# A change to a kernel

A Trainium2 kernel in raw Bass. Each change is traced through the code before it is run; then its result is given, and at the end why.

## The inputs

From the reference program:

~~~python
kernel_name = 'mk_xattn_ffn_d2_seqx_r4_fc6c06'
~~~

The reference program's inputs, by name, type and shape:

~~~text
x: float32 [128, 128, 256]
ctx_1024: float32 [128, 128, 256]
mask_1x1xSxS2_ik1: int32 [1, 1, 128, 128]
L0_xattn_w_q: float32 [256, 256]
L0_xattn_b_q: float32 [256]
L0_xattn_w_k: float32 [256, 256]
L0_xattn_b_k: float32 [256]
L0_xattn_w_v: float32 [256, 256]
L0_xattn_b_v: float32 [256]
L0_xattn_w_o: float32 [256, 256]
L0_xattn_b_o: float32 [256]
L0_ffn_Wg: float32 [256, 8]
L0_ffn_bg: float32 [8]
L0_ffn_W1: float32 [8, 256, 1024]
L0_ffn_b1: float32 [8, 1024]
L0_ffn_W2: float32 [8, 1024, 256]
L0_ffn_b2: float32 [8, 256]
L1_xattn_Wv: float32 [16, 16]
L1_xattn_Wk: float32 [16, 16]
L1_xattn_Wq: float32 [16, 16]
L1_xattn_Wo: float32 [256, 256]
L1_xattn_bo: float32 [256]
L1_ffn_W_fc: float32 [1024, 256]
L1_ffn_W_proj: float32 [256, 1024]
~~~

## The kernel

This version passes the check below. Parts that the changes do not touch are left out, as marked.

~~~python
from contextlib import ExitStack
import numpy as np
import concourse.bass as bass
from concourse import mybir
F32 = mybir.dt.float32
F16 = mybir.dt.float16
BF16 = mybir.dt.bfloat16
I32 = mybir.dt.int32
U32 = mybir.dt.uint32
ALU = mybir.AluOpType
ACT = mybir.ActivationFunctionType
AX = mybir.AxisListType
P = 128
S = 128
D = 256
KB = D // P
HEADS = 16
DK = D // HEADS
PAIR = 2
QB = HEADS // 2
EXP = 8
HID = 1024
HB = HID // P
EPS = 1e-5
LN_X, CTX_X, W_X, QK_X, Y_X, H_X = 10, 6, 8, 6, 6, 6
PARTS = 3
CHUNKS = 4
# ... lines 28 to 33 stand in the diff
def p2(e):
    return float(2.0 ** e)
class Unit:
    def __init__(self, base, off):
        self.base, self.off = base, off
        self.slot, self.slot4 = off % 2, off % 4
        self.static = isinstance(base, int)
        self.no = base * LOOP + off
        self.turn = base * (LOOP // 2) + off // 2
    def back(self, lag):
        return Unit(self.base, self.off - lag)
    def of(self, buffers):
        return buffers[self.no % len(buffers)]
class Sig:
    def __init__(self, sem, per=1):
        self.sem, self.per = sem, per
    def wait(self, eng, unit, k=None):
        k = self.per if k is None else k
        v = unit.no * self.per + k
        if unit.static and v <= 0:
            return
        eng.wait_ge(self.sem, v)
class DmaSig:
    def __init__(self, sems, n=1):
        self.sems, self.n = sems, n
    def inc(self, dma, unit):
        dma.then_inc(self.sems[unit.slot], 16)
    def wait(self, eng, unit):
        if unit.static and unit.no < 0:
            return
# ... lines 64 to 74 stand in the diff
        self.at = {u[0]: i for i, u in enumerate(users)}
    def wait(self, eng, name, unit):
        n = self.at[name]
        step = unit.off + self.users[n][1]
        for m in range(n - 1, n - 1 - 8 * len(self.users), -1):
            _, lag, freed, k = self.users[m % len(self.users)]
            before = Unit(unit.base, step + m // len(self.users) - lag)
            if unit.static and not 0 <= before.off < self.count:
                continue
            freed.wait(eng, before, k)
            return
class Kit:
    def __init__(self, nc, ctx, stage, whole=None):
        self.nc, self.ctx, self.stage, self.whole, self.sems = nc, ctx, stage, whole or self, []
    def sb(self, name, shape, dt):
        return self.ctx.enter_context(self.nc.sbuf_tensor(f"{self.stage}_{name}", shape, dt))
    def ps(self, name, banks=1):
        return self.ctx.enter_context(self.nc.psum_tensor(f"{self.stage}_{name}", [P, 512 * banks], F32))
    def sem(self, name):
        self.whole.sems.append(self.nc.alloc_semaphore(name=f"{self.stage}_{name}"))
        return self.whole.sems[-1]
    def end_phase(self):
        self.nc.clear_and_free_semaphores(self.sems)
        self.nc.all_engine_barrier()
    def sig(self, name, per=1):
        return Sig(self.sem(name), per)
    def dsig(self, name, n=1):
        return DmaSig([self.sem(f"{name}_a"), self.sem(f"{name}_b")], n)
def three_passes(eng, out, l_hi, l_lo, r_hi, r_lo, start, stop):
    eng.matmul(out, l_hi, r_hi, start=start, stop=False)
    eng.matmul(out, l_hi, r_lo, start=False, stop=False)
    return eng.matmul(out, l_lo, r_hi, start=False, stop=stop)
# ... lines 107 to 141 left out
        out[name] = tuple(k.sb(f"{name}_{x}", [P, n_in // P, n_out], F16) for x in ("hi", "lo"))
# ... lines 143 to 147 left out
    bank = [kk.ps(f"prep_ps{i}") for i in range(2)]
    for name, w, tr in mats:
        r, n = w.shape
        hi, lo = out[name]
# ... lines 152 to 168 left out
    s_ld, s_t, s_hi, s_lo, s_row, s_clear = (kk.sem(f"prep_{x}") for x in ("ld", "t", "hi", "lo", "row", "clear"))
    def jobs():
        for n, (blocks, hi, lo) in enumerate(turned):
            yield bank[n % 2][:, 0:len(blocks) * P], hi, lo, n + 1
        for src, hi, lo in plain + biases:
            yield src, hi, lo, 0
    count = len(turned) + len(plain) + len(biases)
    def sync(sp):
        for to, src in loads:
            sp.dma_start(to, src).then_inc(s_ld, 16)
# ... lines 179 to 192 left out
    def tensor(pe):
        pe.wait_ge(c["s_ident"], c["ident_ready"])
        pe.wait_ge(s_ld, 16 * len(loads))
        for n, (blocks, hi, lo) in enumerate(turned):
            if n >= 2:
                pe.wait_ge(s_lo, n - 1)
            for j, x in enumerate(blocks):
                m = pe.transpose(bank[n % 2][:, j * P:(j + 1) * P], x, c["ident"][:, :])
            m.then_inc(s_t, 1)
    def scalar(act):
        act.wait_ge(s_ld, 16 * len(loads))
        for src, hi, lo, t in jobs():
            if t:
                act.wait_ge(s_t, t)
            act.activation(hi, src, ACT.Copy, scale=p2(W_X)).then_inc(s_hi, 1)
    def vector(v):
        v.wait_ge(s_ld, 16 * len(loads))
        for n, (src, hi, lo, t) in enumerate(jobs()):
            v.wait_ge(s_hi, n + 1)
            v.scalar_tensor_tensor(out=lo, in0=src, scalar=p2(W_X), in1=hi, op0=ALU.mult,
                                   op1=ALU.subtract).then_inc(s_lo, 1)
# ... lines 214 to 217 left out
    hi, lo = kk.sb("bv_hi", [P, KB, P], F16), kk.sb("bv_lo", [P, KB, P], F16)
    bank = kk.ps("bv_ps")
    s_ld, s_v, s_pe = (kk.sem(f"bv_{x}") for x in ("ld", "v", "pe"))
    def sync(sp):
        sp.dma_start(column[:, :, :], io["L0_xattn_b_v"].rearrange("o (b p) -> p b o", p=P),
                     allow_slow_non_contiguous=True).then_inc(s_ld, 16)
        sp.dma_start(given[:, :], io["L0_xattn_b_o"].to_broadcast([P, D])).then_inc(s_ld, 16)
    def tensor(pe):
        s_lo, count = ready
        pe.wait_ge(s_lo, count)
        pe.wait_ge(s_v, 3)
        for kb in range(KB):
            m = three_passes(pe, bank[:, 0:D], hi[:, kb, :], lo[:, kb, :], w["wo"][0][:, kb, :], w["wo"][1][:, kb, :],
                             kb == 0, kb == KB - 1)
        m.then_inc(s_pe, 1)
# ... lines 233 to 244 left out
class Norm:
    def __init__(self, k, name, c, ticks_v, ticks_g, valid, products=2):
# ... lines 247 to 250 left out
        self.st = [k.sb(f"{name}_st{i}", [P, PAIR, 6], F32) for i in range(2)]
# ... lines 252 to 294 left out
    def apply_act(self, act, u, x):
        s = u.slot
        self.s_nb.wait(act, u)
        for a in range(PAIR):
            act.activation(self.xn[s][:, a, :], x[:, a, :], ACT.Identity, bias=self.nb[s][:, a:a + 1],
                           scale=self.rs[s][:, a:a + 1]).then_inc(self.s_xn.sem, 1)
    def split_rows(self, g, u, to, s_high, done):
# ... lines 302 to 307 left out
        g.tensor_tensor(to[:, :, 1, :], self.xn[s][:, :, :], to[:, :, 0, :], ALU.subtract).then_inc(done.sem, 1)
    def apply(self, g, u, x):
# ... lines 310 to 312 left out
        for a in range(PAIR):
            g.tensor_scalar(self.xn[s][:, a, :], x[:, a, :], self.mv[s][:, a, 0:1],
                            self.rs[s][:, a:a + 1], ALU.subtract, ALU.mult).then_inc(self.s_xn.sem, 1)
def transpose_pair(pe, bank, x, ident):
    for kb in range(KB):
        for a in range(PAIR):
            at = (kb * PAIR + a) * P
            m = pe.transpose(bank[:, at:at + P], x[:, a, kb * P:(kb + 1) * P], ident)
# ... lines 321 to 323 left out
def rows_out(sp, dst, rows):
    return sp.dma_start(dst.rearrange("(a s) n -> s a n", a=PAIR), rows.rearrange("p a w d -> p a (w d)"))
def columns_in(sp, to, src):
# ... lines 327 to 333 stand in the diff
    NX = 10
    HB2 = 2 * CH
    exp_scale = p2(-2 * QK_X) * (DK ** -0.5 if first else D ** -0.5)
    x_in, x_out, h_out = (io["x"], io["x1"], io["h"]) if first else (io["x2"], io["x3"], io["h3"])
    with ExitStack() as ctx:
        k = Kit(nc, ctx, f"{k0.stage}_loop", k0.whole)
        two = lambda name, shape, dt: [k.sb(f"{name}{i}", shape, dt) for i in range(2)]
        four = lambda name, shape, dt: [k.sb(f"{name}{i}", shape, dt) for i in range(4)]
# ... lines 342 to 349 stand in the diff
        mx = two("mx", [P, PAIR, HEADS], F32)
        nm = two("nm", [P, PAIR, HEADS], F32)
        m3 = two("m3", [P, PAIR, P], F16)
        mT = two("mT", [P, PAIR, S], F16)
        pt = (two if first else four)("pt", [P, HB2, S], F32)
        cut_by = () if first else CUT_BY_MIN + CUT_BY_PRODUCT
# ... lines 356 to 364 left out
        ring3 = [k.ps(f"ring{i}") for i in range(3)]
        score_bank = k.ps("score", 2)
        score_t_bank = k.ps("scoreT", 2)
        av_bank = k.ps("av")
# ... lines 369 to 373 left out
        d_x, d_c, d_xt = k.dsig("d_x"), k.dsig("d_c"), k.dsig("d_xt")
        d_q, d_k, d_x1, d_h = k.dsig("d_q"), k.dsig("d_k"), k.dsig("d_x1"), k.dsig("d_h")
        d_m, d_mp = k.dsig("d_m"), k.dsig("d_mp", 2)
        d_stq, d_stk = k.dsig("d_stq", 6), k.dsig("d_stk", 6 if first else 2)
        d_ct = k.dsig("d_ct")
        g = lambda name, per=1: k.sig(name, per)
        s_tx, s_tc, s_xh, s_xl, s_ch, s_cl = g("s_tx"), g("s_tc"), g("s_xh"), g("s_xl"), g("s_ch"), g("s_cl")
        s_q, s_k, s_v, s_qh, s_ql, s_kh, s_kl, s_ve = (g(n) for n in "s_q s_k s_v s_qh s_ql s_kh s_kl s_vev".split())
        s_s, s_mx, s_st, s_e, s_av = (g(n, NP) for n in "s_s s_mx s_st s_e s_av".split())
        s_ye, s_yt, s_rec, s_yn = (g(n, PAIR) for n in "s_ye s_yt s_rec s_yn".split())
# ... lines 384 to 387 left out
        s_late = k.sem("s_late")
        if first:
            plan = [(3, "t_x"), (8, "t_y"), (3, "q"), (7, "y0"), (2, "t_c"), (3, "k"), (5, "t_max"), (3, "v"),
                    (7, "y1"), (8, "o")]
            shared = (("t_x", "y0", "y1"), ("t_y", "t_c", "t_max", "v"), ("q", "k", "o"))
        else:
            plan = [(8, "t_y"), (4, "t_max"), (1, "q"), (7, "y1"), (6, "y0"), (8, "o")]
            shared = ((), ("t_max", "q", "o"), ("t_y", "y1", "y0"))
        read = {"y0": (s_yn, 1), "y1": (s_yn, 2), "t_y": (s_yl, 1), "o": (s_x1, 1), "t_max": (s_mte, 1),
                "t_x": (s_xl, 1), "q": (s_ql, 1), "k": (s_kl, 1), "v": (s_ve, 1),
                "t_c": (s_cl, 1)}
        ring, bank_of = {}, {}
        for i, products in enumerate(shared):
# ... lines 401 to 406 stand in the diff
        def cut(eng, n):
            with_min = n in CUT_BY_MIN
            def go(u):
                if with_min:
                    s_e.wait(eng, u, n + 1)
                else:
                    s_x[n].wait(eng, u)
                keep, op = (w["keep_min"], ALU.min) if with_min else (w["keep"], ALU.mult)
                p_n = pt[n][:, :, :]
                eng.tensor_tensor(p_n, p_n, keep[:, :].unsqueeze(1).to_broadcast([P, HB2, S]), op).then_inc(s_cut[n].sem, 1)
# ... lines 417 to 422 left out
        with nc.Block() as block:
            @block.sync
            def _(sp):
                def load_x(u):
                    ln0.s_xn.wait(sp, u.back(2))
                    s_x1.wait(sp, u.back(NX))
                    d_x.inc(sp.dma_start(u.of(xin)[:, :, :], xv[u.no]), u)
                def load_xT(u):
                    s_q.wait(sp, u.back(2))
# ... lines 432 to 483 left out
                def stack_k(u):
                    if u.static and u.no < len(kS):
                        sp.wait_ge(s_fill, len(m3) + 2 * (u.no + 1))
# ... lines 487 to 501 left out
                def place_max(u):
                    d_m.wait(sp, u)
                    for hh in range(2):
                        src = md[u.slot].rearrange("(i h b) n -> h i b n", i=PARTS, h=2)[hh]
                        at = 64 * hh + 3 * DK
                        d_mp.inc(sp.dma_start(qS[u.slot4][at:at + PARTS, :, :], src), u)
                if first:
                    tasks = [(5, place_max), (3, stack_k), (2, store_q), (9, store_x1), (0, load_x), (4, store_ct),
                             (4, store_max), (9, store_h), (0, load_c), (2, store_k), (2, stack_q)]
# ... lines 511 to 525 stand in the diff
                    p.memset(t, value).then_inc(s_fill, 1)
                    p.wait_ge(s_fill, n)
                for n, t in enumerate(m3):
                    fill(t[:, :, :], 0.0, n + 1)
                def fill_k(i):
                    for n, at in enumerate((32, 96), len(m3) + 2 * i + 1):
# ... lines 532 to 535 left out
                def maxima(u):
                    s = u.slot
                    s_mx.wait(p, u)
# ... lines 539 to 542 left out
                    def then(ins):
                        n[0] += 1
                        ins.then_inc(s_m3.sem, 1)
                        if n[0] < s_m3.per:
                            s_m3.wait(p, u, n[0])
                            settle(p, ticks_g)
# ... lines 549 to 554 left out
                def ctx_as_v(u):
                    d_c.wait(p, u)
                    s_av.wait(p, u.back(4))
# ... lines 558 to 567 left out
                def bias_x(u):
# ... lines 569 to 571 left out
                    p.tensor_tensor(x, x, w["bo_b"][:, :].unsqueeze(1).to_broadcast([P, PAIR, D]),
                                    ALU.add).then_inc(s_xb.sem, 1)
# ... lines 574 to 576 left out
                def rows1(u):
                    d_h.wait(p, u.back(2))
                    ln1.split_rows(p, u, hr[u.slot], s_hrh, s_hr)
                if first:
# ... lines 581 to 587 stand in the diff
                def free(name, u):
                    bank_of[name].wait(pe, name, u)
                def t_x(u):
# ... lines 591 to 654 left out
                    def go(u):
                        s_mx.wait(pe, u, n)
                        for hh in range(2):
                            pe.matmul(score_bank[:, hh * 512:(hh + 1) * 512], c["identb"][:, :], w["mask"][:, :], start=True,
                                      stop=False, skip_group_check=True)
# ... lines 660 to 683 left out
                    def go(u):
                        s_e.wait(pe, u, n)
                        for hh in range(2):
                            pe.matmul(score_t_bank[:, hh * 512:(hh + 1) * 512], c["identb"][:, :], w["maskT"][:, :],
                                      start=True, stop=False, skip_group_check=True)
# ... lines 689 to 710 left out
                def y_rows(a):
                    def go(u):
                        s_ye.wait(pe, u, a + 1)
                        free(f"y{a}", u)
                        for ch in range(CHUNKS):
                            at = slice(ch * P, (ch + 1) * P)
                            m = pe.transpose(ring[f"y{a}"][:, at], yE[u.slot][:, a, at], ident)
                        m.then_inc(s_yt.sem, 1)
# ... lines 719 to 729 left out
                if first:
                    tasks = [(3, make["t_x"]), (8, make["t_y"]), (7, av(2)), (5, score(3)), (7, score_t(3)),
# ... lines 732 to 735 left out
                else:
                    tasks = [(6, av(0)), (3, score(0)), (8, make["t_y"]), (5, mask_score_t(0)), (4, make["t_max"]),
                             (5, score_t(0)), (3, mask_score(1)), (6, av(1)), (3, score(1)), (5, score_t(1)),
# ... lines 739 to 745 stand in the diff
                    def go(u):
                        after.wait(act, u)
                        for f, ago in freed:
                            f.wait(act, u.back(ago))
                        act.activation(slot_of(dst, u)[:, 0, :, :], v4(src), ACT.Copy, scale=scale).then_inc(done.sem, 1)
# ... lines 751 to 754 left out
                def hi_q(u):
                    s_q.wait(act, u)
                    d_q.wait(act, u.back(2))
                    act.activation(qk[u.slot][:, 0, :, :], v4(ring["q"][:, :]), ACT.Copy,
                                   scale=p2(QK_X - LN_X - W_X)).then_inc(s_qh.sem, 1)
                def hi_k(u):
                    s_k.wait(act, u)
                    d_k.wait(act, u.back(2))
                    act.activation(qk[u.slot][:, 2, :, :], v4(ring["k"][:, :]), ACT.Copy,
                                   scale=p2(QK_X - CTX_X - W_X)).then_inc(s_kh.sem, 1)
                def copy_v(u):
                    s_v.wait(act, u)
                    s_av.wait(act, u.back(4))
                    act.activation(vx[u.slot4][:, :, :, 0:DK],
                                   ring["v"][:, :].rearrange("p (a h d) -> p a h d", a=PAIR, d=DK), ACT.Copy,
                                   scale=p2(-CTX_X - W_X)).then_inc(s_ve.sem, 1)
# ... lines 771 to 775 left out
                def expo(n):
                    def go(u):
                        s_st.wait(act, u, n + 1)
                        s_av.wait(act, u, n + 1 - len(pt))
                        if n in cut_by and n in CUT_BY_PRODUCT:
                            act.activation(pt[n][:, :, :], score_t_bank[:, :].rearrange("p (j n) -> p j n", j=HB2),
                                           ACT.Relu, scale=-exp_scale).then_inc(s_e.sem, 1)
                            return
                        act.activation(pt[n % len(pt)][:, :, :], score_t_bank[:, :].rearrange("p (j n) -> p j n", j=HB2),
                                       ACT.Exp, scale=exp_scale).then_inc(s_e.sem, 1)
                    return go
                def expo_under(n):
                    def go(u):
                        s_e.wait(act, u, n + 1)
                        act.activation(pt[n][:, :, :], pt[n][:, :, :], ACT.Exp, scale=-1.0).then_inc(s_x[n].sem, 1)
                    return go
                def copy_y(a):
                    def go(u):
                        s_av.wait(act, u, 2 * (a + 1))
                        s_yt.wait(act, u.back(2), a + 1)
                        act.activation(yE[u.slot][:, a, :], av_bank[:, :], ACT.Copy).then_inc(s_ye.sem, 1)
                    return go
# ... lines 798 to 800 left out
                if first:
                    tasks = [(5, copy_y(0)), (1, hi_x), (6, hi_y), (5, expo(3)), (1, hi_q), (0, hi_c), (5, copy_y(1)),
                             (4, expo(0)), (3, copy_max), (1, hi_k), (4, expo(1)), (4, expo(2)), (1, copy_v),
                             (7, norm1)]
# ... lines 805 to 811 stand in the diff
                    v.memset(t[:, :, :, DK:2 * DK], 1.0).then_inc(s_ones, 1)
                def lo_part(done, src, dst, w0, after, freed, scale):
                    def go(u):
                        after.wait(v, u)
                        for f, ago in freed:
                            f.wait(v, u.back(ago))
                        v.scalar_tensor_tensor(out=slot_of(dst, u)[:, w0 + 1, :, :], in0=v4(src), scalar=scale,
                                               in1=slot_of(dst, u)[:, w0, :, :], op0=ALU.mult,
                                               op1=ALU.subtract).then_inc(done.sem, 1)
# ... lines 821 to 826 left out
                def norm0_stats(u):
                    d_x.wait(v, u)
                    ln0.stats(v, u, u.of(xin))
                def add_x(u):
# ... lines 831 to 833 left out
                    else:
                        d_x.wait(v, u)
                    d_x1.wait(v, u.back(2))
# ... lines 837 to 844 left out
                def row_max(n):
                    a, g4 = n // 2, n % 2
                    def go(u):
                        s_s.wait(v, u, n + 1)
                        if n == 0:
                            s_m3.wait(v, u.back(2))
                        to = mx[u.slot][:, a, :].rearrange("p (h g j) -> p h g j", h=2, g=2)[:, :, g4, :]
                        v.tensor_reduce(to, score_bank[:, :].rearrange("p (h j n) -> p h j n", h=2, j=CH), AX.X,
                                        ALU.max).then_inc(s_mx.sem, 1)
                    return go
                def norm_y(a):
                    def go(u):
# ... lines 857 to 862 left out
                        v.tensor_tensor(yn[u.slot][:, a, :].rearrange("p (b hh d) -> p hh b d", hh=2, d=DK),
                                        y[:, :, 0:DK].rearrange("p (hh b) d -> p hh b d", hh=2),
                                        r.to_broadcast([P, 2, QB, DK]), ALU.mult).then_inc(s_yn.sem, 1)
                    return go
                if first:
                    tasks = [(7, norm_y(0)), (3, lo_k), (4, row_max(0)), (7, norm_y(1)), (4, row_max(1)), (8, add_x),
                             (4, row_max(2)), (2, lo_x), (4, row_max(3)), (7, lo_y), (2, lo_q), (1, norm0_stats),
                             (1, lo_c), (8, norm1_stats)]
                else:
# ... lines 872 to 878 stand in the diff
        out = bank[:, a * EXP:(a + 1) * EXP]
        at = slice(a * S, (a + 1) * S)
        for kb in range(KB):
            three_passes(pe, out, hT[:, 0, kb, at], hT[:, 1, kb, at], hi[:, kb, :], lo[:, kb, :], kb == 0, False)
        m = pe.matmul(out, c["ones10"][:, 0:S], w["bg"][:, :], start=False, stop=True)
    return m
def late_views(region):
    part = [region[:, i * HID:(i + 1) * HID].bitcast(F16) for i in range(4)]
    wf = tuple(t.rearrange("p (b n) -> p b n", b=KB) for t in part[0:2])
    wp = tuple(t.rearrange("p (b n) -> p b n", b=HB) for t in part[2:4])
    return {"wf": wf, "wp": wp}
def late_pieces(io):
    pieces = []
    for name, to in (("L1_ffn_W_fc", "wfr"), ("L1_ffn_W_proj", "wpr")):
        rows, cols = io[name].shape
# ... lines 894 to 924 left out
    more = [kk.sb(f"expert_raw{i}", [P, HID], F32) for i in range(4)]
# ... lines 926 to 933 left out
    bank = kk.ps("b1_ps")
    s_ld = s_first + [kk.sem(f"expert_ld{i}") for i in range(len(more))]
    s_hi, s_lo, s_b, s_t, s_i = (kk.sem(f"expert_{x}") for x in ("hi", "lo", "b", "t", "i"))
# ... lines 937 to 951 left out
    def tensor(pe):
        pe.wait_ge(s_h, 16)
        gate_products(pe, gate_bank, late, c, h0).then_inc(s_gp, 1)
        pe.wait_ge(s_b, 16)
        pe.transpose(bank[:, 0:EXP * HB], b1r[:, :], c["ident"][0:EXP * HB, 0:EXP * HB]).then_inc(s_t, 1)
# ... lines 957 to 960 left out
    def low(v, some):
        for i in some:
            hi, lo = jobs[i]
            v.wait_ge(s_hi, i + 1)
            v.scalar_tensor_tensor(out=lo, in0=view(i), scalar=p2(W_X), in1=hi, op0=ALU.mult,
                                   op1=ALU.subtract).then_inc(s_lo, 1)
# ... lines 967 to 978 left out
        idx, units = w["idx"], listed.shape[1]
# ... lines 980 to 986 left out
    at = idx[0:1, bass.ds(row, 1), cols].rearrange("p o n -> p (o n)")
    _, values = nc.values_load_multi_w_load_instructions(at, engines=[eng.engine], min_val=0, max_val=EXP - 1,
                                                         skip_runtime_bounds_check_because="VectorE has clamped them")
    return values
def experts(nc, k0, c, w, late, io, n_seq, spare):
    units = n_seq // PAIR
    NC = PAIR * 2 * 2
    with ExitStack() as ctx:
        k = Kit(nc, ctx, f"{k0.stage}_loop", k0.whole)
        two = lambda name, shape, dt: [k.sb(f"{name}{i}", shape, dt) for i in range(2)]
        hT = two("moe_h", [P, 2, KB, PAIR * S], F16)
# ... lines 998 to 1010 left out
        NB = 3
        hid_bank = [k.ps(f"hid{i}") for i in range(NB)]
        def hid(u, n):
            return hid_bank[(u.no * NC + n) % NB]
        y_bank = [[k.ps(f"moe_y{a}{ex}") for ex in range(2)] for a in range(PAIR)]
# ... lines 1016 to 1020 left out
        d_h, d_x, d_o, d_xr = k.dsig("m_h"), k.dsig("m_x"), k.dsig("m_o"), k.dsig("m_xr")
# ... lines 1022 to 1024 left out
        s_m1, s_ge, s_hi, s_lo, s_m2 = (k.sig(f"m_{n}", NC) for n in "m1 ge hi lo m2".split())
# ... lines 1026 to 1037 left out
                def load(u):
                    s_m1.wait(sp, u.back(2))
                    d_h.inc(columns_in(sp, hT[u.slot][:, :, :, :], io["h"][u.no]), u)
                    if u.no == 0:
                        sp.dma_start(w["b2"], io["L0_ffn_b2"].rearrange("(o e) d -> o (e d)", o=1).to_broadcast([P, EXP * D])
                                     ).then_inc(s_b2, 16)
                    s_x2.wait(sp, u.back(2))
                    d_x.inc(sp.dma_start(x1[u.slot][:, :, :], x1v[u.no]), u)
# ... lines 1046 to 1058 left out
                def store(u):
                    s_xb.wait(sp, u)
                    d_o.inc(sp.dma_start(x2v[u.no], x2[u.slot][:, :, :]), u)
# ... lines 1062 to 1301 left out
    def scalar(act):
        act.wait_ge(s_pe, 1)
        act.activation(w["wa"][0][:, 0, :], b1[:, 0:P], ACT.Copy, scale=p2(W_X)).then_inc(s_a, 1)
        act.wait_ge(s_pe, 3)
        act.activation(w["wo"][0][:, :, :], v4(b3[:, :]), ACT.Copy, scale=p2(W_X)).then_inc(s_a, 1)
# ... lines 1307 to 1332 left out
F_X = 4
STEPS, BETA, FIRE = 5, 0.9, 1.0
# ... lines 1335 to 1337 left out
    for _ in range(STEPS):
# ... lines 1339 to 1342 left out
def spike_steps():
    least = []
    for n in range(1, STEPS + 1):
        lo, hi = 0, int(np.array(4.0 * FIRE, np.float32).view(np.uint32))
        while hi - lo > 1:
            mid = (lo + hi) // 2
            if spikes_of(np.array(mid, np.uint32).view(np.float32)) >= n:
                hi = mid
            else:
# ... lines 1352 to 1509 stand in the diff
        for name in ("x1", "x2", "x3"):
            io[name] = nc.dram_tensor(f"{name}_scratch", (n_seq, S, D), F32, kind="Internal").ap()
        for name in ("h", "xn", "h3"):
            io[name] = nc.dram_tensor(f"{name}_scratch", (n_seq // PAIR, PAIR * S, 2 * D), F16, kind="Internal").ap()
        io["ks"] = nc.dram_tensor("ks_scratch", (n_seq // PAIR, 2, 3 * DK, QB, PAIR * S), F16, kind="Internal").ap()
        io["wfr"] = nc.dram_tensor("wfr_scratch", (2, HID, D), F16, kind="Internal").ap()
# ... lines 1516 to 1522 left out
        w_late = late_views(region)
# ... lines 1524 to 1527 left out
        with ExitStack() as c1:
# ... lines 1529 to 1536 left out
            with ExitStack() as tmp:
                kk = Kit(nc, tmp, "prep1", k1)
                split, clear_rows, place_rows, ready = prepare_weights(kk, c, w, mats, biases)
# ... lines 1540 to 1543 left out
        with ExitStack() as c2:
# ... lines 1545 to 1547 left out
            with ExitStack() as tmp:
                kk = Kit(nc, tmp, "prep2", k2)
                most, rest = prepare_experts(kk, c, w, w_late, io, idx_d, first_raw, s_first)
                together(nc, most, prepare_shared_heads(kk, c, w_late, io), rest)
            experts(nc, k2, c, w, w_late, io, n_seq, region[:, 4 * HID:AHEAD * HID])
# ... lines 1553 to 1563 stand in the diff
    import concourse.bacc as _bacc
    from concourse.bass_utils import run_bass_kernel_spmd as _run
    nc = _bacc.Bacc("TRN2", target_bir_lowering=False, num_devices=1)
    arrays, io = {}, {}
    short = {"ctx_1024": "ctx", "mask_1x1xSxS2_ik1": "mask"}
# ... lines 1569 to 1574 left out
        io[key] = nc.dram_tensor(f"in_{key}", a.shape, mybir.dt.from_np(a.dtype), kind="ExternalInput").ap()
    n_seq = io["x"].shape[0]
# ... lines 1577 to 1580 left out
~~~

## The check

Each version is built for the chip and then run in the instruction-level simulator with its race detector on. The run must end, and the outputs must be finite and agree with the reference within bounds. A version can fail by a data race, a semaphore race, a deadlock, NaN or inf, wrong values, a read of memory that it has not written, or a refusal by the build. The simulator fills memory that was never written with NaN and refuses most reads of bytes that still belong to an earlier tile. The race detector takes semaphore waits and drains, with what follows from them, as order. Queue order serves between TensorE's matmuls and transposes, except in the row-tile case below; on another engine it does not order a compute instruction's write after an earlier compute instruction's read, whatever the distance. It also counts as data races, when nothing orders them, two engines on one PSUM bank and 32-partition quadrant, reads included; two matmuls from different row tiles of one tiling mode into one bank and quadrant; and two Pool instructions in which different Q7 cores both read or both write the same 16 partitions, the cores being counted from each operand's start partition. A wait on an engine's compute instruction covers its earlier compute instructions. Most reads of SBUF or PSUM bytes last written under another tensor's name are refused, padding included.

## Change 1, to the kernel above

~~~diff
--- before.py
+++ after.py
@@ -28,6 +28,7 @@
 CH = 4
 M_X = 15
 AHEAD = 9
+NEXT_START, NEXT_DEPTH = 5, 3
 KEPT = 3e38
 LOOP = 4
 CUT_BY_MIN, CUT_BY_PRODUCT = (1,), (3,)
@@ -64,11 +65,18 @@
         eng.wait_ge(self.sems[unit.slot], (unit.turn + 1) * (16 * self.n))
 def settle(eng, ticks):
     eng.sem_inc(ticks, 1)
-def run_steps(eng, tasks, count, depth):
-    for s in range(count + depth):
+def run_steps(eng, tasks, count, depth, then=None, then_depth=0, start=0):
+    def step(tasks, s):
         for lag, task in tasks:
             if 0 <= s - lag < count:
                 task(Unit(0, s - lag))
+    for s in range(count + depth):
+        step(tasks, s)
+        if then and s >= count + start:
+            step(then, s - count - start)
+    if then:
+        for s in range(depth - start, count + then_depth):
+            step(then, s)
 class Bank:
     def __init__(self, users, count):
         self.users, self.count = users, count
@@ -327,7 +335,7 @@
     return sp.dma_start(to.rearrange("p w b n -> p (w b) n"), src, transpose=True)
 def v4(t):
     return t.rearrange("p (b n) -> p b n", b=KB)
-def attention(nc, k0, c, w, io, n_seq, first, raw_ahead=()):
+def attention(nc, k0, c, w, io, n_seq, first, raw_ahead=(), then=None):
     units = n_seq // PAIR
     NP = 4
     DEPTH = 12
@@ -342,8 +350,8 @@
         xin = [k.sb(f"xin{i}", [P, PAIR, D], F32) for i in range(NX if first else 2)]
         cin = two("cin", [P, PAIR, D], F32)
         xT = two("xT", [P, 2, KB, PAIR * S], F16)
-        cT = four("cT", [P, 2, KB, PAIR * S], F16)
-        qk = two("qk", [P, 4, KB, PAIR * S], F16)
+        cT = first and four("cT", [P, 2, KB, PAIR * S], F16)
+        qk = two("qk", [P, 4 if first else 2, KB, PAIR * S], F16)
         qS = four("qS", [P, QB, PAIR * S], F16)
         kS = four("kS", [P, QB, PAIR * S], F16)
         vx = four("vx", [P, PAIR, HEADS, 2 * DK], F32)
@@ -401,6 +409,12 @@
             bank = Bank([(name, lag, *read[name]) for lag, name in plan if name in products], units)
             for name in products:
                 ring[name], bank_of[name] = ring3[i], bank
+        def half_banks(bank):
+            return [bank[:, 0:512], bank[:, 512:1024]]
+        more = then and then(k, half_banks(score_bank) + half_banks(score_t_bank), [ring3[0], av_bank], pt, {
+            "scores": s_mx, "weights": s_e, "products": s_av, "sums": s_ye, "h": d_h, "x": d_x1, "late": s_late})
+        def follow(engine, eng):
+            return more and dict(then=more[engine](eng), then_depth=NEXT_DEPTH, start=NEXT_START) or {}
         def heads(n):
             a, g4 = n // 2, n % 2
             return a, slice(a * S, (a + 1) * S), [4 * g4 + j for j in range(CH)]
@@ -511,15 +525,17 @@
                 else:
                     tasks = [(5, load_c), (1, load_xT), (5, store_max), (3, stack_q), (11, store_x1), (12, store_h),
                              (2, store_q), (8, load_r), (5, place_max), (2, stack_k)]
-                run_steps(sp, tasks + [(0, ahead)], units, DEPTH)
+                run_steps(sp, tasks + [(0, ahead)], units, DEPTH, **follow("sync", sp))
                 if not first:
                     sp.wait_ge(s_late, 64)
+                if more:
+                    more["sync_end"](sp)
                 for s in range(2):
-                    last = Unit(0, units - 2 + s)
-                    d_x1.wait(sp, last)
-                    d_h.wait(sp, last)
+                    end = Unit(0, units - 2 + s)
+                    d_x1.wait(sp, end)
+                    d_h.wait(sp, end)
                     if first:
-                        d_ct.wait(sp, last)
+                        d_ct.wait(sp, end)
             @block.gpsimd
             def _(p):
                 def fill(t, value, n):
@@ -581,7 +597,7 @@
                     tasks = [(6, bias_x), (8, maxima), (5, norm0), (12, rstd1), (12, rows1)]
                 else:
                     tasks = [(11, rows1), (4, maxima), (5, ctx_as_v), (6, cut(p, 3)), (9, rstd1)]
-                run_steps(p, tasks, units, DEPTH)
+                run_steps(p, tasks, units, DEPTH, **follow("gpsimd", p))
             @block.tensor
             def _(pe):
                 ident = c["ident"][:, :]
@@ -739,7 +755,7 @@
                              (1, make["q"]), (7, make["y1"]), (3, mask_score(2)), (5, mask_score_t(2)), (3, score(2)),
                              (6, av(2)), (5, score_t(2)), (6, av(3)), (3, mask_score(3)), (6, make["y0"]),
                              (3, score(3)), (5, score_t(3)), (8, make["o"]), (2, mask_score(0))]
-                run_steps(pe, tasks, units, DEPTH)
+                run_steps(pe, tasks, units, DEPTH, **follow("tensor", pe))
             @block.scalar
             def _(act):
                 def hi_part(done, src, dst, after, freed, scale):
@@ -805,7 +821,7 @@
                 else:
                     tasks = [(5, copy_max), (6, expo(0)), (6, expo(1)), (2, hi_q), (7, copy_y(0)), (6, expo(2)),
                              (7, copy_y(1)), (10, norm1), (6, expo(3)), (6, expo_under(3)), (8, hi_y)]
-                run_steps(act, tasks, units, DEPTH)
+                run_steps(act, tasks, units, DEPTH, **follow("scalar", act))
             @block.vector
             def _(v):
                 for t in vx:
@@ -872,7 +888,7 @@
                     tasks = [(8, norm_y(0)), (10, add_x), (4, row_max(0)), (10, norm1_stats), (9, lo_y),
                              (4, row_max(1)), (8, norm_y(1)), (2, lo_q), (4, row_max(2)), (6, cut(v, 1)),
                              (4, row_max(3))]
-                run_steps(v, tasks, units, DEPTH)
+                run_steps(v, tasks, units, DEPTH, **follow("vector", v))
 def gate_products(pe, bank, w, c, hT):
     hi, lo = w["wg"]
     for a in range(PAIR):
@@ -1352,158 +1368,164 @@
                 lo = mid
         least.append(float(np.array(hi, np.uint32).view(np.float32)))
     return least
-def spiking(nc, k0, c, w, io, n_seq):
+def spiking(k, w, io, n_seq, hid_bank, y_bank, spare, before):
     units = n_seq // PAIR
     NC = HB // 2
     at_least = spike_steps()
-    with ExitStack() as ctx:
-        k = Kit(nc, ctx, f"{k0.stage}_loop", k0.whole)
-        two = lambda name, shape, dt: [k.sb(f"{name}{i}", shape, dt) for i in range(2)]
-        hT = two("sp_h", [P, 2, KB, PAIR * S], F16)
-        x3 = two("sp_x3", [P, PAIR, D], F32)
-        out = two("sp_out", [P, PAIR, D], F32)
-        y = two("sp_y", [P, PAIR, D], F32)
-        cnt = [k.sb(f"sp_cnt{i}", [P, PAIR, D], F32) for i in range(2)]
-        r = [k.sb(f"sp_r{i}", [P, 2, PAIR * S], F32) for i in range(4)]
-        q = [k.sb(f"sp_q{i}", [P, 2, PAIR * S], F32) for i in range(4)]
-        fh = [k.sb(f"sp_fh{i}", [P, 2, PAIR * S], F16) for i in range(4)]
-        fl = [k.sb(f"sp_fl{i}", [P, 2, PAIR * S], F16) for i in range(4)]
-        hid_bank = [k.ps(f"sp_hid{i}") for i in range(4)]
-        y_bank = [k.ps(f"sp_yb{i}") for i in range(2)]
-        d_h, d_x, d_o = k.dsig("p_h"), k.dsig("p_x"), k.dsig("p_o")
-        s_m1, s_r, s_q, s_hi, s_m2 = (k.sig(f"p_{n}", NC) for n in "m1 r q hi m2".split())
-        V_LOW = NC // 2
-        s_lov, s_log = k.sig("p_lov", V_LOW), k.sig("p_log", NC - V_LOW)
-        s_y, s_out = k.sig("p_y"), k.sig("p_out")
-        s_sp = k.sig("p_sp", STEPS)
-        x3v = io["x3"].rearrange("(u a) s d -> u s a d", a=PAIR)
-        outv = io["out"].rearrange("(u a) s d -> u s a d", a=PAIR)
-        def wait_low(eng, u, n):
-            if n < V_LOW:
-                s_lov.wait(eng, u, n + 1)
-            else:
-                s_log.wait(eng, u, n - V_LOW + 1)
-        def low_part(eng, u, n):
-            s_hi.wait(eng, u, n + 1)
-            s_q.wait(eng, u, n + 1)
-            done = s_lov if n < V_LOW else s_log
-            eng.tensor_tensor(fl[n][:, :, :], q[n][:, :, :], fh[n][:, :, :], ALU.subtract).then_inc(done.sem, 1)
-        with nc.Block() as block:
-            @block.sync
-            def _(sp):
-                def load(u):
-                    s_m1.wait(sp, u.back(2))
-                    d_h.inc(columns_in(sp, hT[u.slot][:, :, :, :], io["h3"][u.no]), u)
-                def load_x(u):
-                    s_out.wait(sp, u.back(2))
-                    d_x.inc(sp.dma_start(x3[u.slot][:, :, :], x3v[u.no]), u)
-                def store(u):
-                    s_out.wait(sp, u)
-                    d_o.inc(sp.dma_start(outv[u.no], out[u.slot][:, :, :]), u)
-                run_steps(sp, [(0, load), (1, load_x), (2, store)], units, 3)
-                for s in range(2):
-                    d_o.wait(sp, Unit(0, units - 2 + s))
-            @block.tensor
-            def _(pe):
-                def up(n):
-                    def go(u):
-                        if n == 0:
-                            d_h.wait(pe, u)
-                        s_r.wait(pe, u, n - 3)
-                        hi, lo = w["wf"]
-                        for j in range(2):
-                            cols = slice((2 * n + j) * P, (2 * n + j + 1) * P)
-                            for kb in range(KB):
-                                m = three_passes(pe, hid_bank[n % 4][:, j * 256:(j + 1) * 256], hi[:, kb, cols], lo[:, kb, cols],
-                                                 hT[u.slot][:, 0, kb, :], hT[u.slot][:, 1, kb, :], kb == 0, kb == KB - 1)
-                        m.then_inc(s_m1.sem, 1)
-                    return go
-                def down(n):
-                    def go(u):
-                        wait_low(pe, u, n)
-                        if n == 0:
-                            s_y.wait(pe, u.back(2))
-                        hi, lo = w["wp"]
-                        for j in range(2):
-                            for a in range(PAIR):
-                                o = y_bank[u.slot][:, a * D:(a + 1) * D]
-                                at = slice(a * S, (a + 1) * S)
-                                hb = 2 * n + j
-                                st, sto = hb == 0 and a == 0, hb == HB - 1 and a == PAIR - 1
-                                for i, (l, rr) in enumerate(((fh, hi), (fh, lo), (fl, hi))):
-                                    m = pe.matmul(o, l[n % 4][:, j, at], rr[:, hb, :], start=st and i == 0,
-                                                  stop=sto and i == 2, skip_group_check=True)
-                        m.then_inc(s_m2.sem, 1)
-                    return go
-                tasks = []
-                for n in range(NC):
-                    tasks.append((1, up(n)))
-                    tasks.append((1, down(n - 2)) if n >= 2 else (2, down(n + NC - 2)))
-                run_steps(pe, tasks, units, 3)
-            @block.scalar
-            def _(act):
-                def relu(n):
-                    def go(u):
-                        s_m1.wait(act, u, n + 1)
-                        s_q.wait(act, u.back(1), n + 1)
-                        act.activation(r[n][:, :, :], v4(hid_bank[n][:, :]), ACT.Relu,
-                                       scale=p2(F_X // 2 - LN_X - W_X)).then_inc(s_r.sem, 1)
-                    return go
-                def square(n):
-                    def go(u):
-                        s_r.wait(act, u, n + 1)
-                        s_m2.wait(act, u.back(1), n + 1)
-                        act.activation(fh[n][:, :, :], r[n][:, :, :], ACT.Square).then_inc(s_hi.sem, 1)
-                    return go
-                def copy_y(u):
-                    s_m2.wait(act, u)
-                    s_out.wait(act, u.back(2))
-                    act.activation(y[u.slot][:, :, :], y_bank[u.slot][:, :].rearrange("p (a n) -> p a n", a=PAIR), ACT.Copy,
-                                   scale=p2(-F_X - W_X)).then_inc(s_y.sem, 1)
-                tasks = []
-                for n in range(NC):
-                    tasks += [(1, relu(n)), (1, square(n))]
-                    if n == 1:
-                        tasks.append((2, copy_y))
-                run_steps(act, tasks, units, 3)
-            @block.gpsimd
-            def _(g):
-                def sq(n):
-                    def go(u):
-                        s_r.wait(g, u, n + 1)
-                        wait_low(g, u.back(1), n)
-                        g.tensor_tensor(q[n][:, :, :], r[n][:, :, :], r[n][:, :, :], ALU.mult).then_inc(s_q.sem, 1)
-                    return go
-                def low(n):
-                    return lambda u: low_part(g, u, n)
-                tasks = []
-                for n in range(NC):
-                    tasks += [(1, sq(n))] + ([(1, low(n))] if n >= V_LOW else [])
-                run_steps(g, tasks, units, 3)
-            @block.vector
-            def _(v):
-                def count(n):
-                    def go(u):
-                        yy = y[u.slot][:, :, :]
-                        if n == 0:
-                            s_y.wait(v, u)
-                            s_out.wait(v, u.back(1))
-                            v.tensor_scalar(cnt[0][:, :, :], yy, at_least[0], None, ALU.is_ge).then_inc(s_sp.sem, 1)
-                            return
-                        s_sp.wait(v, u, n)
-                        v.scalar_tensor_tensor(out=cnt[n % 2][:, :, :], in0=yy, scalar=at_least[n],
-                                               in1=cnt[(n - 1) % 2][:, :, :], op0=ALU.is_ge,
-                                               op1=ALU.add).then_inc(s_sp.sem, 1)
-                    return go
-                def add_spikes(u):
-                    d_x.wait(v, u)
-                    d_o.wait(v, u.back(2))
-                    s_sp.wait(v, u)
-                    v.scalar_tensor_tensor(out=out[u.slot][:, :, :], in0=cnt[(STEPS - 1) % 2][:, :, :], scalar=1.0 / STEPS,
-                                           in1=x3[u.slot][:, :, :], op0=ALU.mult, op1=ALU.add).then_inc(s_out.sem, 1)
-                def low(n):
-                    return lambda u: low_part(v, u, n)
-                run_steps(v, [(1, low(0)), (1, low(1))] + [(2, count(n)) for n in range(STEPS)] + [(2, add_spikes)], units, 3)
+    ended = Unit(0, units - 1)
+    two = lambda name, shape, dt: [k.sb(f"{name}{i}", shape, dt) for i in range(2)]
+    hT = two("sp_h", [P, 2, KB, PAIR * S], F16)
+    x3 = two("sp_x3", [P, PAIR, D], F32)
+    out = two("sp_out", [P, PAIR, D], F32)
+    y = two("sp_y", [P, PAIR, D], F32)
+    cnt = [k.sb(f"sp_cnt{i}", [P, PAIR, D], F32) for i in range(2)]
+    r, q = ([t[:, at:at + CH, :].rearrange("p (b j) s -> p b (j s)", b=2) for t in spare] for at in (0, CH))
+    fh = [k.sb(f"sp_fh{i}", [P, 2, PAIR * S], F16) for i in range(4)]
+    fl = [k.sb(f"sp_fl{i}", [P, 2, PAIR * S], F16) for i in range(4)]
+    d_h, d_x, d_o = k.dsig("p_h"), k.dsig("p_x"), k.dsig("p_o")
+    s_m1, s_r, s_q, s_hi, s_m2 = (k.sig(f"p_{n}", NC) for n in "m1 r q hi m2".split())
+    V_LOW = NC // 2
+    s_lov, s_log = k.sig("p_lov", V_LOW), k.sig("p_log", NC - V_LOW)
+    s_y, s_out = k.sig("p_y"), k.sig("p_out")
+    s_sp = k.sig("p_sp", STEPS)
+    x3v = io["x3"].rearrange("(u a) s d -> u s a d", a=PAIR)
+    outv = io["out"].rearrange("(u a) s d -> u s a d", a=PAIR)
+    def wait_low(eng, u, n):
+        if n < V_LOW:
+            s_lov.wait(eng, u, n + 1)
+        else:
+            s_log.wait(eng, u, n - V_LOW + 1)
+    def low_part(eng, u, n):
+        s_hi.wait(eng, u, n + 1)
+        s_q.wait(eng, u, n + 1)
+        done = s_lov if n < V_LOW else s_log
+        eng.tensor_tensor(fl[n][:, :, :], q[n][:, :, :], fh[n][:, :, :], ALU.subtract).then_inc(done.sem, 1)
+    def sync(sp):
+        def load(u):
+            s_m1.wait(sp, u.back(2))
+            if u.no >= units - 2:
+                before["h"].wait(sp, u)
+            d_h.inc(columns_in(sp, hT[u.slot][:, :, :, :], io["h3"][u.no]), u)
+        def load_x(u):
+            s_out.wait(sp, u.back(2))
+            if u.no >= units - 2:
+                before["x"].wait(sp, u)
+            d_x.inc(sp.dma_start(x3[u.slot][:, :, :], x3v[u.no]), u)
+        def store(u):
+            s_out.wait(sp, u)
+            d_o.inc(sp.dma_start(outv[u.no], out[u.slot][:, :, :]), u)
+        return [(0, load), (1, load_x), (2, store)]
+    def sync_end(sp):
+        for s in range(2):
+            d_o.wait(sp, Unit(0, units - 2 + s))
+    def tensor(pe):
+        def up(n):
+            def go(u):
+                if n == 0:
+                    d_h.wait(pe, u)
+                    if u.no == 0:
+                        pe.wait_ge(before["late"], 64)
+                if u.no == 0:
+                    before["scores" if n < 2 else "weights"].wait(pe, ended)
+                s_r.wait(pe, u, n - 3)
+                hi, lo = w["wf"]
+                for j in range(2):
+                    cols = slice((2 * n + j) * P, (2 * n + j + 1) * P)
+                    for kb in range(KB):
+                        m = three_passes(pe, hid_bank[n % 4][:, j * 256:(j + 1) * 256], hi[:, kb, cols], lo[:, kb, cols],
+                                         hT[u.slot][:, 0, kb, :], hT[u.slot][:, 1, kb, :], kb == 0, kb == KB - 1)
+                m.then_inc(s_m1.sem, 1)
+            return go
+        def down(n):
+            def go(u):
+                wait_low(pe, u, n)
+                if n == 0:
+                    s_y.wait(pe, u.back(2))
+                    if u.no == 1:
+                        before["sums"].wait(pe, ended)
+                hi, lo = w["wp"]
+                for j in range(2):
+                    for a in range(PAIR):
+                        o = y_bank[u.slot][:, a * D:(a + 1) * D]
+                        at = slice(a * S, (a + 1) * S)
+                        hb = 2 * n + j
+                        st, sto = hb == 0 and a == 0, hb == HB - 1 and a == PAIR - 1
+                        for i, (l, rr) in enumerate(((fh, hi), (fh, lo), (fl, hi))):
+                            m = pe.matmul(o, l[n % 4][:, j, at], rr[:, hb, :], start=st and i == 0,
+                                          stop=sto and i == 2, skip_group_check=True)
+                m.then_inc(s_m2.sem, 1)
+            return go
+        tasks = []
+        for n in range(NC):
+            tasks.append((1, up(n)))
+            tasks.append((1, down(n - 2)) if n >= 2 else (2, down(n + NC - 2)))
+        return tasks
+    def scalar(act):
+        def relu(n):
+            def go(u):
+                s_m1.wait(act, u, n + 1)
+                if u.no == 0:
+                    before["products"].wait(act, ended)
+                s_q.wait(act, u.back(1), n + 1)
+                act.activation(r[n][:, :, :], v4(hid_bank[n]), ACT.Relu,
+                               scale=p2(F_X // 2 - LN_X - W_X)).then_inc(s_r.sem, 1)
+            return go
+        def square(n):
+            def go(u):
+                s_r.wait(act, u, n + 1)
+                s_m2.wait(act, u.back(1), n + 1)
+                act.activation(fh[n][:, :, :], r[n][:, :, :], ACT.Square).then_inc(s_hi.sem, 1)
+            return go
+        def copy_y(u):
+            s_m2.wait(act, u)
+            s_out.wait(act, u.back(2))
+            act.activation(y[u.slot][:, :, :], y_bank[u.slot][:, :].rearrange("p (a n) -> p a n", a=PAIR), ACT.Copy,
+                           scale=p2(-F_X - W_X)).then_inc(s_y.sem, 1)
+        tasks = []
+        for n in range(NC):
+            tasks += [(1, relu(n)), (1, square(n))]
+            if n == 1:
+                tasks.append((2, copy_y))
+        return tasks
+    def gpsimd(g):
+        def sq(n):
+            def go(u):
+                s_r.wait(g, u, n + 1)
+                if u.no == 0:
+                    before["products"].wait(g, ended)
+                wait_low(g, u.back(1), n)
+                g.tensor_tensor(q[n][:, :, :], r[n][:, :, :], r[n][:, :, :], ALU.mult).then_inc(s_q.sem, 1)
+            return go
+        def low(n):
+            return lambda u: low_part(g, u, n)
+        tasks = []
+        for n in range(NC):
+            tasks += [(1, sq(n))] + ([(1, low(n))] if n >= V_LOW else [])
+        return tasks
+    def vector(v):
+        def count(n):
+            def go(u):
+                yy = y[u.slot][:, :, :]
+                if n == 0:
+                    s_y.wait(v, u)
+                    s_out.wait(v, u.back(1))
+                    v.tensor_scalar(cnt[0][:, :, :], yy, at_least[0], None, ALU.is_ge).then_inc(s_sp.sem, 1)
+                    return
+                s_sp.wait(v, u, n)
+                v.scalar_tensor_tensor(out=cnt[n % 2][:, :, :], in0=yy, scalar=at_least[n],
+                                       in1=cnt[(n - 1) % 2][:, :, :], op0=ALU.is_ge,
+                                       op1=ALU.add).then_inc(s_sp.sem, 1)
+            return go
+        def add_spikes(u):
+            d_x.wait(v, u)
+            d_o.wait(v, u.back(2))
+            s_sp.wait(v, u)
+            v.scalar_tensor_tensor(out=out[u.slot][:, :, :], in0=cnt[(STEPS - 1) % 2][:, :, :], scalar=1.0 / STEPS,
+                                   in1=x3[u.slot][:, :, :], op0=ALU.mult, op1=ALU.add).then_inc(s_out.sem, 1)
+        def low(n):
+            return lambda u: low_part(v, u, n)
+        return [(1, low(0)), (1, low(1))] + [(2, count(n)) for n in range(STEPS)] + [(2, add_spikes)]
+    return {"sync": sync, "sync_end": sync_end, "tensor": tensor, "scalar": scalar, "gpsimd": gpsimd, "vector": vector}
 def build(nc, io, n_seq=128):
     with ExitStack() as ctx:
         k = Kit(nc, ctx, "all")
@@ -1553,11 +1575,7 @@
             k2.end_phase()
         with ExitStack() as c3:
             k3 = Kit(nc, c3, "phase3")
-            attention(nc, k3, c, w_late, io, n_seq, False)
-            k3.end_phase()
-        with ExitStack() as c4:
-            k4 = Kit(nc, c4, "phase4")
-            spiking(nc, k4, c, w_late, io, n_seq)
+            attention(nc, k3, c, w_late, io, n_seq, False, then=lambda k, *shared: spiking(k, w_late, io, n_seq, *shared))
 _ROWS = ("L0_xattn_b_q", "L0_xattn_b_k", "L0_xattn_b_v", "L0_xattn_b_o", "L0_ffn_bg", "L1_xattn_bo")
 def kernel(**inputs):
     import numpy as _np
~~~

### Trace

1. The diff, in order.
- `NEXT_START, NEXT_DEPTH = 5, 3` are added.
- `run_steps` gains `then`, run after the own tasks of step s, at its own step s - count - start.
- `attention` gains `then`. `cT` exists only when `first`; `qk` shrinks to 2 planes in the second attention.
- `more` hands over four half banks of score and scoreT, `ring3[0]`, `av_bank`, the `pt` tensors and seven signals. `follow` supplies each engine's added tasks.
- SP calls `sync_end`; `last` is renamed `end`. All five `run_steps` calls take `follow`.
- `spiking` becomes task lists: `r` and `q` are halves of `pt`, and waits on `before[...]` are added. Its PSUM and Block are removed.
- `build` drops phase 4 and the `end_phase` and barrier between it and phase 3.

2. Shapes. `HB2` = 8, so each `pt[n]` is [128, 8, 128] F32. `t[:, 0:4, :]` with b=2 becomes [128, 2, 256], and the `CH` half likewise. This equals the old `r` and `q` shape, and the bytes are disjoint. `half_banks` slices give 512 fp32, one bank each; `v4` turns one into [128, 2, 256]. These fit.

3. Does PSUM reuse conflict? For the second attention `shared[0]` is `()`, so `ring3[0]` has no user in the printed plan. `up(0)` and `up(1)` for unit 0 wait `s_mx` of unit 63 (value 256), after the last `row_max`. `up(2)` and `up(3)` wait `s_e` of unit 63, after the last `expo`. `down(0)` of unit 1 waits `s_ye` of unit 63 before `av_bank` is overwritten. Closed by `before[...].wait(pe, ended)`.

4. Is `pt` overwritten while `av` reads it? `relu` and `sq` of unit 0 wait `before["products"]`, which is `s_av` at 256; all `av` reads are then complete. Closed.

5. DRAM. `load(u)` runs on SP at step 69+u (count 64, start 5). By then `store_h`, lag 12, has issued units up to 57+u. `rows1` waits `d_h` of u.back(2), so a store of a unit shows that the unit two before has landed, and SP waits on that chain. Units 62 and 63 wait `before["h"]`. `x3` has the same form with `before["x"]`. The parts of `store_h` that are left out are not needed for the remaining question.

6. Do the steps of the engines stay compatible once `then` is merged? `step(tasks, s)` comes first and `step(then, s - count - start)` second, so an own task of step s+1 stands behind the added tasks of step s. With count 64, added step 0 is at s = 69 and added step 1 at s = 70. Tasks with lag 1 for spiking unit 0 therefore sit at s = 70 on each engine.

7. Are the attention dependencies all from an equal or earlier step? Take PE `y0`, lag 6, which waits `s_ye.wait(pe, u, a + 1)`. ACT produces it in `copy_y(0)`, lag 7, one step later. The last `y0` is unit 63 at PE step 69; `copy_y(0)` of unit 63 is at ACT step 70. ACT's added step 0 at s = 69 contains no task of lag 0, so ACT reaches step 70 freely. This skew is harmless with start 5.

8. Next skew: PE `(8, make["o"])` against V `(9, lo_y)`. The output product for unit u sits at PE step u+8, while the low half of its transposed y is written at V step u+9. The body of `o` is left out; that `o` consumes what `lo_y` makes rests on the names and on `lo_y`'s place between `t_y` and `o`. Each PE `o` thus waits for V one step ahead. Without `then` this is fine, because V's step s+1 needs nothing behind PE's `o` of step s.

9. Run it with the added tasks. At PE step 69, `o` of unit 61 needs V step 70's own `lo_y`. V's added step 0 is empty, so V gets there. At PE step 70, `o` of unit 62 needs V step 71's `lo_y` of unit 62. V must first finish its added step 1 at s = 70: `low(0)` of spiking unit 0. That runs `s_hi.wait(eng, u, n + 1)`, value 1, from ACT `square(0)`, which waits `s_r` from `relu(0)`, which waits `s_m1` value 1. That increment belongs to PE `up(0)`, in PE's added step 1 at s = 70, behind `o` of unit 62. The loop is PE `o`(62) → V `lo_y`(62) → V `low(0)` → ACT `square(0)` → ACT `relu(0)` → PE `up(0)` → PE `o`(62).

10. Is there a second loop that avoids the left-out body of `o`? Pool has `(9, rstd1)` and V has `(10, norm1_stats)`, after `(10, add_x)`. The reciprocal deviation of a unit needs its statistics, so Pool step s depends on V step s+1. At Pool step 70 `rstd1` takes unit 61, whose `norm1_stats` is at V step 71. V is at `low(0)` of s = 70, which also has `s_q.wait(eng, u, n + 1)`, value 1. Pool's `sq(0)` of unit 0 makes it, in Pool's added step 1 at s = 70, after `rstd1`(61). Pool waits for V and V for Pool. The body of `rstd1` is left out too, but a statistic cannot be used before it exists.

11. Could an engine step around this? The Trainium skill's PSUM page states strict FIFO queues for ScalarE, VectorE and GpSimdE and matmuls in program order on TensorE. A blocking `wait_ge` also holds everything behind it in the same stream. The waits in `low_part` have positive targets (1) and are not skipped by `v <= 0`. No other engine increments `s_m1` or `s_q`.

12. Remaining places. The added semaphores number 16: six for DMA, five from `m1 r q hi m2`, two low signals, `s_y`, `s_out` and `s_sp`. `sync_end` waits only on `d_o`. `s_late` is waited for on PE before `wf` is read. None of these lifts the loops. The narrower `qk` leaves planes 0 and 1; `hi_q` writes plane 0, and `lo_q` writes `w0 + 1`, whose argument is left out.

13. Weighing. Memory handover is guarded by explicit waits. The merged order meets skewed lags: `o` 8 against `lo_y` 9, and `rstd1` 9 against `norm1_stats` 10, both still active past step 69. Either loop stops V, Pool and PE near step 70 on every schedule. The expected first failure is a hang; the residual doubt is in the left-out bodies.

Verdict before the run: it deadlocks (chance of passing: 5 in 100).

### Result

The version deadlocked.

~~~text
DeadlockException: Deadlock detected!
simulate(): machine quiescent with 13 timeline(s) still parked — deadlock:
  Core 0: DVE waits for ACT, ACT waits for PE, PE waits for DVE.
  Core 0: DVE is stuck at I-148481 (EventSemaphore, just before kernel.py:1402): phase3_loop_p_hi (Sem194) is 0 and must be >= 1. ACT I-144130 (Activation, kernel.py:1477) would add 1, but comes 4 instructions after I-144124, where ACT is stuck; 255 more instructions would add to it.
  Core 0: ACT is stuck at I-144124 (EventSemaphore, just before kernel.py:766): phase3_loop_s_y2 (Sem172) is 62 and must be >= 63. PE I-135218 (Matmult, kernel.py:328) would add 1, but comes 3 instructions after I-135215, where PE is stuck; 1 more instruction would add to it.
  Core 0: PE is stuck at I-135215 (Matmult, kernel.py:328): phase3_loop_s_yn (Sem168) is 126 and must be >= 127. DVE I-148490 (TensorTensor, kernel.py:879) would add 1, but comes 6 instructions after I-148481, where DVE is stuck; 1 more instruction would add to it.
  Core 0: PL is stuck at I-123170 (EventSemaphore, just before kernel.py:285): phase3_loop_ln1b_s_mv (Sem118) is 122 and must be >= 124. DVE 
~~~

## Trying a fix

Steps 9 and 10 found it: DVE's `p_hi` is `low(0)`, ACT's `s_y2` likely `hi_y`(62). PE's 127 is 63*2+1, `norm_y(0)`(63) at step 71, through `t_y`'s bank. PL's cut line fits `rstd1`(61). Added lag 1 must reach own step 73: start 8.

~~~diff
--- before.py
+++ after.py
@@ -29,5 +29,5 @@
 M_X = 15
 AHEAD = 9
-NEXT_START, NEXT_DEPTH = 5, 3
+NEXT_START, NEXT_DEPTH = 8, 3
 KEPT = 3e38
 LOOP = 4
~~~

Added tasks of lag 1 now start at step 73, behind the last own tasks of PE (71), ACT and V (73). Pool keeps only `rows1`(63), SP the last stores; no added task up to unit 61's loads appears to need these, so no loop remains. Semaphore and space totals are unchanged. The risk is the spiking work on shared `pt` and PSUM, which the deadlock left unrun, though its handover waits look complete. Chance of passing: 83 in 100.

The patched version passed the check.

The run confirms that the deadlock is gone and that the handed-over `pt` and PSUM pass; the patched version was not run on a chip. "must reach own step 73" holds at most for one common start. By the printed lags, one step later on DVE alone puts `low(0)` behind its own step 71. By that count the patch orders more than needed: it gives up three steps of overlap on all engines. The count of the smaller shift rests partly on left-out bodies. The `hi_y` reading rests on left-out lines.

## Why change 1 failed

The rule comes from the code and the message: an in-order stream blocks at a wait, so until that wait is met an own task behind an added one cannot serve the engine on which that added task depends. Formerly `spiking` had its own Block after `k3.end_phase()`, so no attention task stood behind it. A chip would hang too, since the Trainium skill's page on debugging hangs names unsatisfiable semaphore waits as a cause.

The trace in hindsight. Steps 6, 9 and 10 decided it: DVE's added step 1 at s = 70 stands before its own step 71. The reported ring differs in two links from step 9's: PE stops earlier, at `t_y` of unit 62 on the shared bank, and ACT likely stops in `hi_y`. Step 3 tested the handed-over banks, but the reuse order of the third shared bank was not recounted there. Step 8's link from `o` to `lo_y` rested on names and left-out bodies, and no run tested it alone.

Step 10's Pool wait is supported by the message. The patched version moves `low(0)` of unit 0 to step 73, behind the last `norm_y`, `lo_y` and `norm1_stats`, so it has neither the reported ring nor the loops of steps 9 and 10.

To carry over. When a following phase's tasks are merged into per-engine step loops, compare each dependency's lags, including reuse waits on shared banks. If an engine's next own step must serve another's current step, any added task on the serving engine that waits, directly or through other engines, for work behind that current step must stand after the serving task.
